# A change to a kernel

A Trainium2 kernel in raw Bass. Each change is traced through the code before it is run; then its result is given, and at the end why.

## The inputs

From the reference program:

~~~python
kernel_name = 'mk_xattn_ffn_d2_seqx_r4_4afe63'
~~~

The reference program's inputs, by name, type and shape:

~~~text
x: float32 [16, 128, 512]
ctx_1024: float32 [16, 128, 256]
fside_BxSx2_0: float32 [16, 128, 2]
L0_xattn_Wq: float32 [512, 2048]
L0_xattn_Wk: float32 [256, 2048]
L0_xattn_Wv: float32 [256, 2048]
L0_xattn_Wo: float32 [2048, 512]
L0_xattn_gq: float32 [128]
L0_xattn_gk: float32 [128]
L0_ffn_W1: float32 [1024, 512]
L0_ffn_b1: float32 [1024]
L0_ffn_W2: float32 [1024, 1024]
L0_ffn_b2: float32 [1024]
L0_ffn_W3: float32 [512, 1024]
L0_ffn_b3: float32 [512]
L1_xattn_Wq: float32 [512, 512]
L1_xattn_Wkv: float32 [256, 1024]
L1_xattn_Wout: float32 [512, 512]
L1_xattn_bout: float32 [512]
L1_ffn_W_q: float32 [512, 128]
L1_ffn_keys: float32 [2, 64, 64]
L1_ffn_down_embed: float32 [1024, 512]
L1_ffn_up_embed: float32 [1024, 512]
L1_ffn_gate_w: float32 [512, 2048]
L1_ffn_up_w: float32 [512, 2048]
L1_ffn_down_w: float32 [2048, 512]
~~~

## The kernel

This version passes the check below. Parts that the changes do not touch are left out, as marked.

~~~python
from contextlib import ExitStack
import concourse.bass as bass
from concourse import mybir
ALU = mybir.AluOpType
ACT = mybir.ActivationFunctionType
AX = mybir.AxisListType
F32 = mybir.dt.float32
F32R = mybir.dt.float32r
I32 = mybir.dt.int32
U32 = mybir.dt.uint32
P = 128
T = 2048
NB = 16
DM = 512
KD = DM // P
CD = 256
KC = CD // P
# ... lines 18 to 20 left out
AHEAD_FROM = 24
# ... lines 22 to 31 left out
def product(pe, out, pairs, first=True, last=True):
    terms = [t for a, b in pairs for t in part_products(a, b)]
    for n, (st, mv) in enumerate(terms):
        mm = pe.matmul(out, st, mv, start=first and n == 0, stop=last and n == len(terms) - 1)
    return mm
# ... lines 37 to 55 left out
def l0_attention(place, sem, bank, ident, ident_in, x, ctxT, wq, wk, wv, wo, gq, gk, x1):
    H, D, HALF, G = 16, 128, 8, 4
    W = HALF * D
    STEPS = 2 * NB
# ... lines 60 to 71 left out
    wqp = [parts(f"wq{g}", [P, KD, G * D]) for g in range(2)]
    wkp = [parts(f"wk{g}", [P, KC, G * D]) for g in range(2)]
    wvp = [parts(f"wv{g}", [P, KC, G * D]) for g in range(2)]
    wop = [parts(f"wo{g}", [P, G, DM]) for g in range(2)]
# ... lines 76 to 82 left out
    q_sb = [sb(f"q_sb{g}", [P, G * D], F32) for g in range(2)]
    k_sb = [sb(f"k_sb{g}", [P, G * D], F32) for g in range(2)]
    v_sb = [sb(f"v_sb{g}", [P, G * D], F32) for g in range(2)]
    qT_sb = [sb(f"qT_sb{g}", [P, G * P], F32) for g in range(2)]
    kT_sb = [sb(f"kT_sb{g}", [P, G * P], F32) for g in range(2)]
    junk = [sb(f"junk{g}", [P, 2 * G, P], mybir.dt.bfloat16) for g in range(2)]
    prob = [sb(f"prob{g}", [P, G, P], F32) for g in range(2)]
    pT_sb = [sb(f"pT_sb{g}", [P, G * P], F32) for g in range(2)]
    oTp = [parts(f"oT{g}", [P, G, P]) for g in range(2)]
# ... lines 92 to 97 left out
    ssq = [sb(f"ssq{g}", [P, 2, G], F32) for g in range(2)]
    rms = [sb(f"rms{g}", [P, 3, 2 * G], F32) for g in range(2)]
    constants = sb("constants", [P, 3, 2 * G], F32)
    mx = [sb(f"mx{g}", [P, 2, G], F32) for g in range(2)]
    den = [sb(f"den{g}", [P, 2, G], F32) for g in range(2)]
    names = """ident_loaded x_loaded ctx_loaded xres_loaded0 xres_loaded1 xres_loaded2 xres_loaded3 xres_loaded4 xres_loaded5
        g_loaded stats_ready ln_eps ln_ready xn_ready xT_turned xT_hi xT_lo ctx_hi ctx_split set eps_added0 eps_added1 stored
        s_turn y_begun y_ready y_added wq0_staged wv_staged wk_staged wq1_staged wo0_staged wo1_staged""".split()
    names += [f"{n}{g}" for g in range(2) for n in """q_made k_made v_made q_copied v_copied q_squared k_squared
# ... lines 107 to 110 left out
    S = {n: sem("a_" + n) for n in names}
    def at(n, s):
        return S[n], s + 1
    def there(s):
        return not isinstance(s, int) or 0 <= s < STEPS
# ... lines 116 to 128 left out
    def staged(n, h):
        raw = LANDS[h][load_of(n)]
        g = int(n[2])
        if load_of(n) != n:
            return raw.rearrange("p (k w) -> p k w", k=KC)[:, :, g * G * D:(g + 1) * G * D]
# ... lines 134 to 148 left out
    FIRST, LOOP0, END0, LOOP1, END1, LAST = -1, 3, NB - 2, NB + 2, AHEAD_FROM, STEPS + 1
# ... lines 150 to 160 left out
    def sync(sp, ahead):
# ... lines 162 to 165 left out
        def load_x(s):
            row = sp.snap((s - NB) * P)
            if not (isinstance(s, int) and s == NB):
                sp.wait_ge(*at("xn_ready", s - 1))
            sp.dma_start(x_in[:], x[bass.ds(row, P), :]).then_inc(S["x_loaded"], 16)
# ... lines 171 to 175 left out
        def store(s):
            row, col = sp.snap((s - NB) * P), sp.snap((s - NB) * DM)
            sp.wait_ge(S["y_added"], s + 1)
            sp.dma_start(x1[bass.ds(row, P), :], xres[:].rearrange("p b d -> p (b d)")[:, bass.ds(col, DM)]).then_inc(S["stored"], 16)
        def step(s, second_half=True, storing=True):
# ... lines 181 to 189 left out
            if second_half and there(s + 2):
                load_x(s + 2)
            if now == STEPS - 1:
# ... lines 193 to 195 left out
            if now is not None and AHEAD_FROM <= now < STEPS - 1:
# ... lines 197 to 213 left out
    def gpsimd(pool, ahead):
        def fetch(n, h, after=()):
            q, k, v, o = (w[h].rearrange("(k p) w -> p k w", p=P) for w in (wq, wk, wv, wo))
            src = {"wq0": q[:, :, 0:G * D], "wq1": q[:, :, G * D:W], "wv": v, "wk": k, "wo0": o[:, 0:G], "wo1": o[:, G:2 * G]}[n]
# ... lines 218 to 230 left out
        def root(s):
            pool.wait_ge(*at("stats_ready", s))
            pool.tensor_tensor(ln_t[:], mv[:, 1:2], constants[:, 2, 0:1], ALU.add).then_inc(S["ln_eps"], 1)
            pool.wait_ge(*at("ln_eps", s))
            pool.tensor_tensor(mv[:, 1:2], ln_t[:], constants[:, 1, 0:1], ALU.pow).then_inc(S["ln_ready"], 1)
        def step(s, roots=False):
            now = s if isinstance(s, int) else None
            if now == FIRST:
                for n in ("wq0", "wk", "wq1", "wv", "wo0", "wo1"):
                    fetch(n, 0)
                for i, value in enumerate((D * EPS, -0.5, EPS)):
                    pool.memset(constants[:, i, :], value).then_inc(S["set"], 1)
                pool.wait_ge(S["set"], 3)
                root(0)
                split_ctx(0)
                root(1)
            if there(s):
                means(s, 0)
            if now is not None and AHEAD_FROM < now < STEPS:
                ahead["gpsimd"](pool, now)
            if now == NB - 1:
                split_lo(pool, "wq0", 1)
                fetch("wq1", 1, after=[("wq0", 2)])
# ... lines 254 to 261 stand in the diff
                root(s + 2)
            if now == 0:
                fetch("wq0", 1, after=[("wq0", 1)])
                fetch("wv", 1, after=[("wk0", 1), ("wk1", 1)])
                fetch("wk", 1, after=[("wv0", 1), ("wv1", 1)])
            if now == NB - 1:
                fetch("wo0", 1, after=[("wk0", 2), ("wk1", 2)])
                fetch("wo1", 1, after=[("wq1", 2)])
        all_steps(pool, step, roots=True)
    def tensor(pe, ahead):
        def turn(out_bank, src, what):
            for j in range(4):
                t = pe.transpose(bank[out_bank][:, j * P:(j + 1) * P], src[:, j * P:(j + 1) * P], ident[:])
            t.then_inc(S[what], 1)
        def turn_x(s):
            if isinstance(s, int) and s == 0:
                pe.wait_ge(S["ident_loaded"], 16)
            pe.wait_ge(*at("xn_ready", s))
            turn(2, xn, "xT_turned")
        def queries(s, g):
            if g == 0:
                pe.wait_ge(*at("xT_lo", s))
            new_weights(pe, s, f"wq{g}")
            pairs = [((xTp[0][:, k, :], xTp[1][:, k, :]), (wqp[g][0][:, k, :], wqp[g][1][:, k, :])) for k in range(KD)]
            product(pe, bank[(7, 3)[g]][:], pairs).then_inc(S[f"q_made{g}"], 1)
        def keys(s, g):
            if isinstance(s, int) and s == 0 and g == 0:
# ... lines 289 to 295 stand in the diff
                if isinstance(s, int) and s == 1:
                    pe.wait_ge(*at("v_copied0", 0))
            else:
                pe.wait_ge(*at("q_copied1", s))
            new_weights(pe, s, f"wv{g}")
            pairs = [((ctxp[0][:, k, :], ctxp[1][:, k, :]), (wvp[g][0][:, k, :], wvp[g][1][:, k, :])) for k in range(KC)]
            product(pe, bank[(6, 3)[g]][:], pairs).then_inc(S[f"v_made{g}"], 1)
        def turn_q(s, g):
            if g == 0:
                pe.wait_ge(*at("q_copied0", s))
            elif there(s - 1):
                pe.wait_ge(*at("y_added", s - 1))
            turn((1, 0)[g], q_sb[g], f"q_turned{g}")
        def turn_k(s, g):
# ... lines 310 to 315 left out
        def score(s, g):
# ... lines 317 to 319 left out
            for j in range(G):
# ... lines 321 to 328 left out
        def mix(s, g):
            pe.wait_ge(*at(f"pT_copied{g}", s))
            if g == 1 and there(s + 1):
                pe.wait_ge(*at("v_copied0", s + 1))
            for j in range(G):
                c = slice(j * P, (j + 1) * P)
                mm = pe.matmul(bank[(0, 6)[g]][:, c], v_sb[g][:, c], pT_sb[g][:, c], start=True, stop=True)
            mm.then_inc(S[f"mixed{g}"], 1)
        def output(s, g):
            pe.wait_ge(*at(f"oT_lo{g}", s))
            new_weights(pe, s, f"wo{g}")
            pairs = [((oTp[g][0][:, j, :], oTp[g][1][:, j, :]), (wop[g][0][:, j, :], wop[g][1][:, j, :])) for j in range(G)]
            mm = product(pe, bank[0][:], pairs, first=g == 0, last=g == 1)
            mm.then_inc(S[("y_begun", "y_ready")[g]], 1)
        def step(s):
            now = s if isinstance(s, int) else None
            if there(s):
# ... lines 346 to 382 stand in the diff
            if there(s + 1) and not (isinstance(s, int) and s == FIRST):
                values(s + 1, 0)
            if there(s):
                turn_p(s, 0)
# ... lines 387 to 396 stand in the diff
            act.wait_ge(*at("xT_turned", s))
            if there(s - 1):
                act.wait_ge(*at("q_made1", s - 1))
            act.activation(flat(xTp[0]), bank[2][:], ACT.Copy).then_inc(S["xT_hi"], 1)
        def split_ctx(s):
            act.wait_ge(S["ctx_loaded"], 16 * (s + 1))
            if there(s - 1):
                act.wait_ge(*at("v_made1", s - 1))
            act.activation(ctxp[0][:], ctx_in[:], ACT.Copy).then_inc(S["ctx_hi"], 1)
        def square_q(s, g):
            act.wait_ge(*at(f"q_copied{g}", s))
            for j in range(G):
                a = act.activation(junk[g][:, j, :], q_sb[g][:, j * D:(j + 1) * D], ACT.Square, accum_out=ssq[g][:, 0, j:j + 1])
            a.then_inc(S[f"q_squared{g}"], 1)
# ... lines 411 to 417 stand in the diff
            act.wait_ge(*at(f"v_made{g}", s))
            act.activation(v_sb[g][:], bank[(6, 3)[g]][:], ACT.Copy).then_inc(S[f"v_copied{g}"], 1)
        def copy_qT(s, g):
            act.wait_ge(*at(f"q_turned{g}", s))
            act.activation(qT_sb[g][:], bank[(1, 0)[g]][:], ACT.Copy).then_inc(S[f"qT_copied{g}"], 1)
        def exps(s, g):
            act.wait_ge(*at(f"bias_ready{g}", s))
            for j in range(G):
                a = act.activation(prob[g][:, j, :], bank[(1, 3)[g]][:, j * P:(j + 1) * P], ACT.Exp,
                                   bias=mx[g][:, 1, j:j + 1], scale=rms[g][:, 0, j:j + 1],
                                   accum_out=den[g][:, 0, j:j + 1])
            a.then_inc(S[f"exped{g}"], 1)
        def split_o(s, g):
            act.wait_ge(*at(f"mixed{g}", s))
            act.activation(flat(oTp[g][0]), bank[(0, 6)[g]][:], ACT.Copy).then_inc(S[f"oT_hi{g}"], 1)
        def step(s):
            now = s if isinstance(s, int) else None
            if there(s - 1):
                split_o(s - 1, 0)
            if there(s) and now != 0:
# ... lines 438 to 447 stand in the diff
            if now is not None and AHEAD_FROM < now <= AHEAD_FROM + 4:
                ahead["split_hi"](act, now - AHEAD_FROM - 1)
            if now == NB - 1:
                split_hi(act, "wq0", 1)
            if now == NB:
# ... lines 453 to 464 stand in the diff
            if now == FIRST:
                split_ctx(0)
                split_hi(act, "wq0", 0)
            if there(s + 1):
                split_xT(s + 1)
            if now == FIRST:
                for n in ("wk0", "wk1", "wq1", "wv0", "wv1"):
                    split_hi(act, n, 0)
            if there(s):
                square_q(s, 1)
            if now == NB - 1:
                split_hi(act, "wk0", 1)
# ... lines 477 to 492 stand in the diff
            if now in (0, NB):
# ... lines 494 to 501 stand in the diff
        chain = [0]
        def then(ins):
            chain[0] = chain[0] + 1
            ins.then_inc(S["s_turn"], 1)
            dve.wait_ge(S["s_turn"], chain[0])
        def statistics(s):
            if isinstance(s, int):
                for i in {0: (0,), 1: (1,), 2: (2,), 4: (3, 4, 5)}.get(s, ()):
                    dve.wait_ge(S[f"xres_loaded{i}"], 16)
            if isinstance(s, int) and s == 1:
                dve.wait_ge(*at("xn_ready", 0))
            then(dve.bn_stats(bn[:], xres[:].rearrange("p b d -> p (b d)")[:, bass.ds(s * DM, DM)]))
            dve.bn_aggr(mv[:], bn[:]).then_inc(S["stats_ready"], 1)
        def layer_norm(s, first_half):
# ... lines 516 to 519 left out
                dve.wait_ge(*at("ln_ready", s))
                dve.tensor_copy(kept, mv[:])
                dve.tensor_scalar(xn[:], xres[:].rearrange("p b d -> p (b d)")[:, bass.ds(s * DM, DM)], mv[:, 0:1], mv[:, 1:2],
                                  ALU.subtract, ALU.mult).then_inc(S["xn_ready"], 1)
            else:
                dve.wait_ge(S["x_loaded"], 16 * (s - NB + 1))
                then(dve.tensor_copy(ln_now[:], kept))
                dve.tensor_scalar(xn[:], x_in[:], ln_now[:, 0:1], ln_now[:, 1:2], ALU.subtract, ALU.mult
                                  ).then_inc(S["xn_ready"], 1)
        def split_xT(s):
            dve.wait_ge(*at("xT_hi", s))
            dve.tensor_tensor(flat(xTp[1]), bank[2][:], flat(xTp[0]), ALU.subtract).then_inc(S["xT_lo"], 1)
        def copy_q(s, g):
            dve.wait_ge(*at(f"q_made{g}", s))
            dve.tensor_copy(q_sb[g][:], bank[(7, 3)[g]][:]).then_inc(S[f"q_copied{g}"], 1)
# ... lines 535 to 541 stand in the diff
            dve.wait_ge(*at(f"k_turned{g}", s))
            dve.tensor_scalar(kT_sb[g][:], bank[(6, 1)[g]][:], gqk[:, 2:3], None, ALU.mult).then_inc(S[f"kT_copied{g}"], 1)
        def maxima(s, g):
            dve.wait_ge(*at(f"scored{g}", s))
            then(dve.tensor_reduce(mx[g][:, 0, :], bank[(1, 3)[g]][:].rearrange("p (h k) -> p h k", h=G),
                                   AX.X, ALU.max))
            dve.scalar_tensor_tensor(mx[g][:, 1, :], mx[g][:, 0, :], -1.0, rms[g][:, 0, 0:G], ALU.mult, ALU.mult
                                     ).then_inc(S[f"bias_ready{g}"], 1)
        def normalise(s, g):
            dve.wait_ge(*at(f"exped{g}", s))
            then(dve.reciprocal(den[g][:, 1, :], den[g][:, 0, :]))
            dve.tensor_tensor(prob[g][:], prob[g][:], den[g][:, 1, :].unsqueeze(2).to_broadcast([P, G, P]),
                              ALU.mult).then_inc(S[f"normed{g}"], 1)
        def copy_pT(s, g):
            dve.wait_ge(*at(f"p_turned{g}", s))
# ... lines 557 to 563 left out
            dve.tensor_tensor(r, r, bank[0][:], ALU.add).then_inc(S["y_added"], 1)
        def step(s, first_half=False):
            now = s if isinstance(s, int) else None
            dve.sem_clear(S["s_turn"])
            chain[0] = 0
            if there(s - 1):
                maxima(s - 1, 1)
            if now == FIRST:
                statistics(0)
            if there(s + 1):
                layer_norm(s + 1, first_half or now == NB - 2)
            if now == FIRST:
                statistics(1)
            if now == 0:
                split_lo(dve, "wv0", 0)
# ... lines 579 to 584 stand in the diff
                split_lo(dve, "wo1", 1)
# ... lines 586 to 618 stand in the diff
                split_xT(s + 1)
            if now == FIRST:
                for n in ("wk0", "wk1", "wq1"):
                    split_lo(dve, n, 0)
            if there(s):
                copy_kT(s, 0)
            if there(s - 1):
                add_y(s - 1)
# ... lines 627 to 633 stand in the diff
            if now in (0, NB):
                split_lo(dve, "wo0", now // NB)
# ... lines 636 to 646 stand in the diff
            if there(s):
                copy_kT(s, 1)
# ... lines 649 to 656 stand in the diff
    HID = 1024
    KH = HID // P
    CH = 512
# ... lines 660 to 666 stand in the diff
                      + " relu0 2 relu1 2 h21_lo 2 b12 .0625 bn .03125 mv .03125 root .03125 constants .03125")
    def sb(name, shape, dtype):
        return place("f_" + name, shape, dtype, spots[name])
    def parts(name, shape):
        return sb(name + "_hi", shape, F32R), sb(name + "_lo", shape, F32R)
    w1p = parts("w1", [P, KD, HID])
    w2p = [parts(f"w2{n}", [P, KH, P]) for n in range(KH)]
    w3p = [parts(f"w3{n}", [P, 2, DM]) for n in range(KH // 2)]
    stage = [sb(f"stage{i}", [P, PIECE], F32) for i in range(2)]
    x_in = [sb(f"x_in{i}", [P, DM], F32) for i in range(2)]
    res = [sb(f"res{i}", [P, DM], F32) for i in range(2)]
    xTp = parts("xT", [P, KD, CH])
    h1p = parts("h1", [P, KH, CH])
    h2p = [parts(f"h2{i}", [P, CH]) for i in range(2)]
    relu = [sb(f"relu{i}", [P, CH], F32) for i in range(2)]
    b12 = sb("b12", [P, 2, KH], F32)
# ... lines 683 to 685 left out
    rooted = sb("root", [P, 2], F32)
# ... lines 687 to 690 left out
    S = {n: sem("f_" + n) for n in names}
    def tile_of(c, j):
        return TPC * c + j + 1
    def hid(c, layer, m):
        return 2 * KH * c + layer * KH + m + 1
# ... lines 696 to 719 left out
    def split_hi(act, i):
        act.wait_ge(S[f"w_first{i}" if i < 2 else f"w_staged{i % 2}"], 16 * max(1, i // 2))
        if ORDER[i] in FREE:
            act.wait_ge(A[FREE[ORDER[i]]], 2 * NB)
        act.activation(home(i, 0), raw(i), ACT.Copy).then_inc(S["w_hi"], 1)
    def split_lo(pool, i):
        pool.wait_ge(S["w_hi"], i + 1)
        pool.tensor_tensor(home(i, 1), raw(i), home(i, 0), ALU.subtract).then_inc(S["w_cut"], 1)
    def load_x(sp, c, j):
        row = sp.snap((c * TPC + j) * P)
        if not (isinstance(c, int) and c == 0 and j < 2):
            sp.wait_ge(S["xT_turned"], tile_of(c, j) - 2)
        sp.dma_start(x_in[j % 2][:], x1[bass.ds(row, P), :]).then_inc(S[f"x_loaded{j % 2}"], 16)
    def kept_in(j, last):
        return x_in[j % 2] if last and j >= 2 else res[j % 2]
    def kept_there(c, j, last):
        if last and j >= 2:
            return S[f"x_loaded{j % 2}"], 16 * (2 * NC + 1)
        return S[f"res_loaded{j % 2}"], 16 * (2 * c + j // 2 + 1)
    def loads_ahead(sp, s):
        if s == AHEAD_FROM:
# ... lines 741 to 754 stand in the diff
            row = sp.snap((c * TPC + j) * P)
            if last and j >= 2:
                sp.wait_ge(S["xT_turned"], tile_of(c, j))
            elif not (first and j < 2):
                sp.wait_ge(S[f"stored{j % 2}"], 16 * (2 * c + j // 2))
            there, _ = kept_there(c, j, last)
            sp.dma_start(kept_in(j, last)[:], x1[bass.ds(row, P), :]).then_inc(there, 16)
        def store(c, j, last=False):
            row = sp.snap((c * TPC + j) * P)
            sp.wait_ge(S["y_added"], tile_of(c, j))
            sp.dma_start(x2[bass.ds(row, P), :], kept_in(j, last)[:]).then_inc(S[f"stored{j % 2}"], 16)
        def step(c, first=False):
            load_res(c, 0, first)
            load_res(c, 1, first)
            for j in range(TPC):
                load_x(sp, c + 1, j)
# ... lines 771 to 774 left out
        sp.wait_ge(A["stored"], 16 * NB)
        sp.dma_start(b3r[:], b3).then_inc(S["b3_loaded"], 16)
        step(0, first=True)
# ... lines 778 to 784 left out
        for j in range(TPC):
            store(NC - 1, j, last=True)
        for i in range(2):
            sp.wait_ge(S[f"stored{i}"], 16 * 2 * NC)
    def root(pool, c, j):
        pool.wait_ge(S["stats_ready"], tile_of(c, j))
        pool.tensor_tensor(rooted[:, j % 2:j % 2 + 1], mv[:, j % 2, 1:2], constants[:, 0:1], ALU.add).then_inc(S["eps_added"], 1)
        pool.wait_ge(S["eps_added"], tile_of(c, j))
        pool.tensor_tensor(mv[:, j % 2, 1:2], rooted[:, j % 2:j % 2 + 1], constants[:, 1:2], ALU.pow).then_inc(S["ln_ready"], 1)
    def gpsimd_ahead(pool, s):
        if s == AHEAD_FROM + 1:
            pool.memset(constants[:, 0:1], EPS).then_inc(S["set"], 1)
            pool.memset(constants[:, 1:2], -0.5).then_inc(S["set"], 1)
        if s <= AHEAD_FROM + 4:
# ... lines 799 to 810 stand in the diff
            pool.tensor_tensor(kept_in(j, last)[:], kept_in(j, last)[:], b3r[:], ALU.add).then_inc(S["bias_added"], 1)
        def step(c, first=False, last=False):
            if not first:
                add_bias(c - 1, 2)
                add_bias(c - 1, 3)
            add_bias(c, 0, last)
            add_bias(c, 1, last)
            if not last and not first:
                for j in range(TPC):
                    root(pool, c + 1, j)
        for i in range(4, len(ORDER)):
            if i in (9, 13):
                root(pool, 1, (i - 9) // 2)
                root(pool, 1, (i - 9) // 2 + 1)
# ... lines 825 to 828 left out
        step(0, first=True)
# ... lines 830 to 835 left out
    def turn_x(pe, c, j):
# ... lines 837 to 842 left out
    def hidden1(pe, c, m):
        first = isinstance(c, int) and c == 0
# ... lines 845 to 851 left out
        pairs = [((w1p[0][:, k, cols], w1p[1][:, k, cols]), (xTp[0][:, k, :], xTp[1][:, k, :])) for k in range(KD)]
        product(pe, bank[HB[m % 2]][:], pairs).then_inc(S["h_made"], 1)
    def tensor(pe, ahead):
        def hidden2(c, m, first):
# ... lines 856 to 858 left out
            for k in range(KH):
# ... lines 860 to 862 left out
                mm = product(pe, bank[HB[m % 2]][:], [pair], first=k == 0, last=k == KH - 1)
            mm.then_inc(S["h_made"], 1)
        def output(c, m, first):
# ... lines 866 to 868 left out
            if m == 0 and first:
                pe.wait_ge(A["y_added"], 2 * NB)
            elif m == 0:
                pe.wait_ge(S["y_added"], tile_of(c, 0) - 1)
            for j in range(TPC):
                rows = slice(j * P, (j + 1) * P)
                mm = product(pe, bank[j][:], [((h2p[m % 2][0][:, rows], h2p[m % 2][1][:, rows]),
                                               (w3p[m // 2][0][:, m % 2, :], w3p[m // 2][1][:, m % 2, :]))], first=m == 0, last=m == KH - 1)
            mm.then_inc(S["y_made"], 1)
        def step(c, first=False, last=False):
            for m in range(BEGUN if first else 0, KH):
                hidden1(pe, c, m)
            for m in range(KH):
# ... lines 882 to 884 left out
                if not last and m in (2, 6):
                    turn_x(pe, c + 1, m // 2 - 1)
                    turn_x(pe, c + 1, m // 2)
                if last:
                    ahead["tensor"](pe, m)
            output(c, KH - 1, first)
        step(0, first=True)
# ... lines 892 to 894 left out
    def split_x_hi(act, c, j):
        act.wait_ge(S["xT_turned"], tile_of(c, j))
        out = xTp[0][:, :, j * P:(j + 1) * P]
        act.activation(out, tile_bank(c, j).rearrange("p (k t) -> p k t", k=KD), ACT.Copy).then_inc(S["xT_hi"], 1)
    def hidden_hi(act, c, layer, m):
        if isinstance(c, int) and c == 0 and m == 0:
            if layer == 0:
                act.wait_ge(S["b12_loaded"], 32)
            else:
                act.wait_ge(A["stored"], 16 * NB)
        act.wait_ge(S["h_made"], hid(c, layer, m))
        if layer == 1 and m >= 2:
            act.wait_ge(S["y_made"], KH * c + m - 1)
        out = h1p[0][:, m, :] if layer == 0 else h2p[m % 2][0][:]
        act.activation(out, bank[HB[m % 2]][:], ACT.Relu, bias=b12[:, layer, m:m + 1]).then_inc(S["h_hi"], 1)
    def scalar(act, ahead):
# ... lines 911 to 917 stand in the diff
                        split_hi(act, i)
                if last:
                    ahead["scalar"](act, 0, m)
            for m in range(KH):
                hidden_hi(act, c, 1, m)
                if first:
                    for i in SLOTS.get((1, m), ()):
                        split_hi(act, i)
                if last:
                    ahead["scalar"](act, 1, m)
                if not last and m in (2, 6):
                    split_x_hi(act, c + 1, m // 2 - 1)
                    split_x_hi(act, c + 1, m // 2)
        step(0, first=True)
# ... lines 932 to 935 left out
    def statistics(dve, c, j):
# ... lines 937 to 943 left out
    def layer_norm(dve, c, j):
# ... lines 945 to 947 left out
    def split_x_lo(dve, c, j):
        dve.wait_ge(S["xT_hi"], tile_of(c, j))
        hi, lo = (p[:, :, j * P:(j + 1) * P] for p in xTp)
        dve.tensor_tensor(lo, tile_bank(c, j).rearrange("p (k t) -> p k t", k=KD), hi, ALU.subtract).then_inc(S["xT_lo"], 1)
    def hidden_lo(dve, c, layer, m):
        if not (isinstance(c, int) and c == 0 and layer == 0 and m < 2):
            dve.wait_ge(S["h_lo"], hid(c, layer, m) - 2)
        hi, lo = (p[:, m, :] if layer == 0 else p[:] for p in (h1p if layer == 0 else h2p[m % 2]))
        dve.wait_ge(S["h_hi"], hid(c, layer, m))
        dve.tensor_scalar(relu[m % 2][:], bank[HB[m % 2]][:], b12[:, layer, m:m + 1], 0.0, ALU.add, ALU.max
                          ).then_inc(S["relu_ready"], 1)
        dve.wait_ge(S["relu_ready"], hid(c, layer, m))
        dve.tensor_tensor(lo, relu[m % 2][:], hi, ALU.subtract).then_inc(S["h_lo"], 1)
    def vector(dve, ahead):
        def add_y(c, j, last=False):
            dve.wait_ge(S["bias_added"], tile_of(c, j))
            dve.wait_ge(S["y_made"], KH * (c + 1))
            dve.tensor_tensor(kept_in(j, last)[:], kept_in(j, last)[:], bank[j][:], ALU.add).then_inc(S["y_added"], 1)
# ... lines 966 to 972 stand in the diff
                if last:
                    ahead["vector"](dve, 0, m)
            for m in range(KH):
                if not last and m in (0, 4):
                    statistics(dve, c + 1, m // 2)
                    statistics(dve, c + 1, m // 2 + 1)
                if not last and m in (1, 5):
                    layer_norm(dve, c + 1, m // 2)
                    layer_norm(dve, c + 1, m // 2 + 1)
                hidden_lo(dve, c, 1, m)
                if not last and m in (2, 6):
                    split_x_lo(dve, c + 1, m // 2 - 1)
                    split_x_lo(dve, c + 1, m // 2)
                if last:
                    ahead["vector"](dve, 1, m)
        step(0, first=True)
# ... lines 989 to 999 left out
    def attention_over(engine):
        engine.wait_ge(S["y_made"], KH)
# ... lines 1002 to 1005 left out
    ahead = {"loads": loads_ahead, "gpsimd": gpsimd_ahead, "root": root, "turn_x": turn_x, "hidden1": hidden1, "split_hi": split_hi,
             "split_x_hi": split_x_hi, "hidden_hi": hidden_hi, "statistics": statistics, "layer_norm": layer_norm,
             "split_x_lo": split_x_lo, "hidden_lo": hidden_lo}
    return over, ahead, {"sync": sync, "gpsimd": gpsimd, "tensor": tensor, "scalar": scalar, "vector": vector}
def l1_attention(place, sem, bank, score_banks, ident, over, x2, ctxT, pos, wq, wkv, wo, bo, wr, keys_in, x3):
    H, D, PAD = 32, 16, 32
    ROT = D // 2
# ... lines 1013 to 1035 left out
    cos2 = sb("cos2", [P, NB, D], F32)
    sin2 = sb("sin2", [P, NB, D], F32)
    cos_now = sb("cos_now", [P, D], F32)
    qk = [sb(f"qk{i}", [P, H, D], F32) for i in range(2)]
    rotA = [sb(f"rotA{i}", [P, H, D], F32) for i in range(2)]
    rotB = [sb(f"rotB{i}", [P, H, D], F32) for i in range(2)]
# ... lines 1042 to 1044 left out
    ones = sb("ones", [P, 3 * D], F32)
# ... lines 1046 to 1062 left out
    loads = """x_loaded0 x_loaded1 x_loaded2 x_loaded3 x_loaded4 x_loaded5 x_loaded6 ctx_loaded pos_loaded bo_loaded w_staged keys_loaded stored""".split()
    names = """w_hi w_cut set pads_set stats_ready ln_eps ln_ready
        xn_ready xT_turned xT_hi xT_lo ctx_hi ctx_lo q_made k_made v_made q_copied k_copied v_copied rotA0 rotA1 rotB0
# ... lines 1066 to 1069 left out
    S = {n: sem("l_" + n) for n in loads + ["cleared"] + names}
# ... lines 1071 to 1087 left out
    def load_x(sp, i):
        tiles = TILES[i]
        sp.dma_start(x_all[:, tiles, :], x2.rearrange("(b p) d -> p b d", p=P)[:, tiles, :]).then_inc(S[f"x_loaded{i}"], 16)
# ... lines 1091 to 1101 left out
    def loads_ahead(sp):
# ... lines 1103 to 1108 left out
        for i in range(4):
            load_x(sp, i)
        load_weights(sp, 2)
        over["hidden_made"](sp, 1, 3)
        load_x(sp, 4)
        over["hidden_made"](sp, 1, 4)
        load_x(sp, 5)
        over["hidden_made"](sp, 1, 7)
        sp.dma_start(bor[:], bo).then_inc(S["bo_loaded"], 16)
    def sync(sp, ahead):
        def store(s):
            row = sp.snap(s * P)
            sp.wait_ge(*at("y_added", s))
            sp.dma_start(x3[bass.ds(row, P), :], x_of(s)).then_inc(S["stored"], 16)
# ... lines 1123 to 1131 left out
        load_x(sp, 6)
# ... lines 1133 to 1136 left out
    def root(pool, s):
        pool.wait_ge(*at("stats_ready", s))
        pool.tensor_tensor(ln_t[:], mv[:, 1:2], constants[:, 0:1], ALU.add).then_inc(S["ln_eps"], 1)
        pool.wait_ge(*at("ln_eps", s))
        pool.tensor_tensor(mv[:, 1:2], ln_t[:], constants[:, 1:2], ALU.pow).then_inc(S["ln_ready"], 1)
# ... lines 1142 to 1144 left out
    def by_cosine(pool, s, i):
# ... lines 1146 to 1149 left out
        pool.tensor_tensor(rotA[i][:], qk[i][:], cos_now[:].unsqueeze(1).to_broadcast([P, H, D]), ALU.mult).then_inc(S[f"rotA{i}"], 1)
# ... lines 1151 to 1161 left out
    def gpsimd_ahead(pool):
# ... lines 1163 to 1168 left out
        for i, value in enumerate((0.0, 1.0, 0.0)):
            pool.memset(ones[:, i * D:(i + 1) * D], value).then_inc(S["pads_set"], 1)
# ... lines 1171 to 1175 left out
        for t in range(2):
            root(pool, t)
        by_cosine(pool, 0, 0)
        by_cosine(pool, 0, 1)
        root(pool, 2)
# ... lines 1181 to 1183 left out
    def gpsimd(pool, ahead):
# ... lines 1185 to 1191 left out
        def step(s):
# ... lines 1193 to 1202 left out
            if there(s + 4):
                root(pool, s + 4)
# ... lines 1205 to 1210 left out
        root(pool, 3)
# ... lines 1212 to 1226 left out
    def project(pe, b, act, kt, wp, cols, what):
        pairs = [((act[0][:, k, :], act[1][:, k, :]), (wp[0][:, k, cols], wp[1][:, k, cols])) for k in range(kt)]
        product(pe, bank[b][:], pairs).then_inc(S[what], 1)
    def x_bank(s):
        return {0: 6, 1: 7}.get(s, 4) if isinstance(s, int) else 4
    def turn_x(pe, s):
# ... lines 1233 to 1247 left out
    def keys(pe, s):
# ... lines 1249 to 1255 left out
        project(pe, 6, ctxp, KC, wkvp, slice(0, DM), "k_made")
# ... lines 1257 to 1274 left out
    def score(pe, s, f):
# ... lines 1276 to 1279 left out
        for t in range(4):
            for j in range(4):
                rows = slice(PAD * j, PAD * j + D)
# ... lines 1283 to 1290 left out
    def score_shifted(pe, s, f):
# ... lines 1292 to 1294 left out
        for t in range(4):
            for j in range(4):
                rows = slice(PAD * j, PAD * j + D + 1)
# ... lines 1298 to 1308 left out
    def sum_up(pe, s):
# ... lines 1310 to 1314 left out
        for f in range(2):
            for j in range(4):
                mm = pe.matmul(bank[6][PAD * j:PAD * (j + 1), :], ones[:, D * (1 - f):D * (3 - f)],
# ... lines 1318 to 1343 left out
    def route_queries(pe, c):
# ... lines 1345 to 1353 left out
        pairs = [((wrp[0][:, k, :], wrp[1][:, k, :]), (yT_of(c, 0, k), yT_of(c, 1, k))) for k in range(KD)]
        product(pe, bank[(5, 4, 5, 1)[c]][:], pairs).then_inc(S["rq_made"], 1)
# ... lines 1356 to 1365 left out
    def tensor_ahead(pe, m):
        if m == 3:
            free_to_use(pe)
            turn_x(pe, 0)
# ... lines 1370 to 1372 left out
        if m == 5:
            turn_x(pe, 1)
# ... lines 1375 to 1379 left out
    def tensor(pe, ahead):
        def step(s):
# ... lines 1382 to 1415 left out
            if there(s + 3):
                turn_x(pe, s + 3)
# ... lines 1418 to 1426 left out
        turn_x(pe, 2)
# ... lines 1428 to 1447 left out
    def copy_qk(act, s, i):
        act.wait_ge(*at(("q_made", "k_made")[i], s))
# ... lines 1450 to 1453 left out
    def copy_v(act, s):
# ... lines 1455 to 1459 left out
        own = v_sb[:].rearrange("p h w -> p (h w)").rearrange("p (g u d) -> p g u d", u=4, d=D)[:, :, 0:4:3, :]
        act.activation(own, bank[5][:].rearrange("p (g f d) -> p g f d", f=2, d=D), ACT.Copy
# ... lines 1462 to 1471 left out
    def exps(act, s, f):
        act.wait_ge(*at(f"shifted{f}", s))
        act.activation(probT[f][:].rearrange("p j t q -> p (j t q)"), score_banks, ACT.Exp, scale=D ** -0.5
# ... lines 1475 to 1603 left out
    def statistics(dve, s):
# ... lines 1605 to 1609 left out
    def layer_norm(dve, s):
# ... lines 1611 to 1614 left out
    def copy_cosines(dve, s):
        if there(s - 1):
            dve.wait_ge(*at("rotA1", s - 1))
        dve.tensor_copy(cos_now[:], cos2[:].rearrange("p b d -> p (b d)")[:, bass.ds(s * D, D)]
# ... lines 1619 to 1623 left out
    def by_sine(dve, s, i):
        dve.wait_ge(*at(("q_copied", "k_copied")[i], s))
        t = sin2[:].rearrange("p b d -> p (b d)")[:, bass.ds(s * D, D)].rearrange("p (r k) -> p r k", k=2)
# ... lines 1627 to 1631 left out
    def rope(dve, s, i):
# ... lines 1633 to 1636 left out
        dve.tensor_tensor(roped[i][:, :, 0:D], rotA[i][:], rotB[i][:], ALU.add).then_inc(S[f"roped{i}"], 1)
    def maxima(dve, s, f):
        dve.wait_ge(*at(f"scored{f}", s))
        m = roped[0][:].rearrange("p (t j) w -> p j t w", j=4)[:, :, 4 * f:4 * f + 4, D]
# ... lines 1641 to 1665 left out
        before = t - 2 if isinstance(t, int) and t > SHORT else t - 1
# ... lines 1667 to 1683 left out
    def vector_ahead(dve, layer, m):
# ... lines 1685 to 1694 left out
        if layer == 1 and m == 2:
            statistics(dve, 0)
            layer_norm(dve, 0)
            statistics(dve, 1)
        if layer == 1 and m == 3:
            x_lo(dve, 0)
            layer_norm(dve, 1)
            statistics(dve, 2)
# ... lines 1703 to 1710 left out
        if layer == 1 and m == 6:
            copy_cosines(dve, 1)
            layer_norm(dve, 2)
            statistics(dve, 3)
        if layer == 1 and m == 7:
            by_sine(dve, 1, 0)
    def vector(dve, ahead):
        def step(s):
# ... lines 1719 to 1734 left out
            if there(s + 3):
                layer_norm(dve, s + 3)
            if there(s + 4):
                statistics(dve, s + 4)
# ... lines 1739 to 1777 left out
    ahead = {"first_load": first_load, "loads": loads_ahead, "gpsimd": gpsimd_ahead, "tensor": tensor_ahead, "scalar": scalar_ahead, "vector": vector_ahead}
    known = {"stored": S["stored"], "s_turn": S["s_turn"], "keys_loaded": S["keys_loaded"], "r_kept": S["r_kept"], "z_ready": S["z_ready"],
# ... lines 1780 to 1782 left out
PAIRS, NC, TPC = INTER // (J * P), T // CH, CH // P
W = J * P
NG, ND = KD * W, J * DM
def l1_mlp_experts(place, sem, bank, before, x3, table, gate, up, down, iota, out):
    TOP, NE, SLOTS, PER = 8, 1024, 6, 2
    STEPS = PAIRS * NC
# ... lines 1789 to 1794 left out
    spots |= spots_of(200, "junk 2 hot 1 row .5 share .5 dot .5 act_of .5 coef .5") | spots_of(206.96875, "iota .03125")
# ... lines 1796 to 1805 left out
    junk = sb("junk", [P, PER, DM], mybir.dt.bfloat16)
# ... lines 1807 to 1812 left out
    which = sb("which", [P, 4, TOP], U32)
# ... lines 1814 to 1828 left out
    S = {n: sem("m_" + n) for n in names}
    S |= {n: before[n] for n in ("stored", "s_turn")}
# ... lines 1831 to 1848 left out
    taken = [[] for _ in range(2 * STEPS)]
    for g in range(GROUPS):
        taken[FIRST + g * (2 * STEPS - FIRST) // GROUPS].append(g)
# ... lines 1852 to 1859 left out
    def sync(sp):
        def load_x(t):
            if t >= 2:
                sp.wait_ge(S["dotted"], (t - 1) * TOP // PER)
            sp.dma_start(x_in[t % 2][:], x3[t * P:(t + 1) * P, :]).then_inc(S[f"x_loaded{t % 2}"], 16)
        load_weights(sp, 1)
        sp.wait_ge(S["stored"], 16 * NB)
        load_x(0)
        load_x(1)
        tiles, pair = 2, 2
        for n in range(2 * STEPS):
# ... lines 1871 to 1873 left out
            if taken[n] and tiles < NB and tile_of(taken[n][-1]) == tiles - 1:
                load_x(tiles)
                tiles += 1
        for t in range(NB):
            sp.wait_ge(S["y_added"], TPC * (PAIRS - 1) * NC + t + 1)
            sp.wait_ge(S["spent"], (t + 1) * TOP // PER)
            sp.dma_start(out[t * P:(t + 1) * P, :], y[:, t, :]).then_inc(S["stored"], 16)
        sp.wait_ge(S["stored"], 2 * 16 * NB)
    def gate_and_up(pe, n, c, slot, j):
# ... lines 1883 to 1889 left out
        product(pe, bank[2 * j][:], [([gate_of(slot, q, k, j) for q in range(2)], xs[k]) for k in range(KD)]
                ).then_inc(S["gate_made"], 1)
        product(pe, bank[2 * j + 1][:], [([up_of(slot, q, k, j) for q in range(2)], xs[k]) for k in range(KD)]
# ... lines 1893 to 1897 left out
    def tensor(pe):
        def down(n, slot, j, first=False):
            pe.wait_ge(S["prod_lo"], J * n + j + 1)
            for b in range(TPC):
# ... lines 1902 to 1904 left out
                mm = product(pe, bank[4 + b][:], [([prodp[j][q][:, rows] for q in range(2)],
# ... lines 1906 to 1930 left out
        down(STEPS - 1, 1, J - 1)
# ... lines 1932 to 1947 left out
    def scalar(act):
# ... lines 1949 to 1961 left out
        for n in range(STEPS):
# ... lines 1963 to 1971 left out
    def gpsimd(pool):
# ... lines 1973 to 1982 left out
        ahead = SLOTS // PER
        for n in range(2 * STEPS):
# ... lines 1985 to 2010 left out
    def vector(dve):
# ... lines 2012 to 2060 left out
        def dots(g):
# ... lines 2062 to 2065 left out
            for k in picks(g):
                slot, lap = (t * TOP + k) % SLOTS, (t * TOP + k) // SLOTS
                dve.wait_ge(S[f"got{slot}"], 16 * (lap + 1))
                d = dve.scalar_tensor_tensor(junk[:, k % PER, :], x_in[t % 2][:], ln[:, 2 * t:2 * t + 1], ring[slot][:, 0:DM],
# ... lines 2070 to 2086 left out
        for n in range(STEPS):
            dve.sem_clear(S["s_turn"])
            chain[0] = 0
            for j in range(J):
                if n:
                    multiply(dve, n, j)
                if j == 0 and n:
                    if n == 1:
                        dve.wait_ge(S["stored"], 16 * NB)
# ... lines 2096 to 2109 left out
        add_y(STEPS - 1)
    ahead = {"first_load": first_load, "tensor": tensor_ahead, "multiplied": multiplied, "scalar": scalar_ahead, "vector": vector_ahead}
# ... lines 2112 to 2120 left out
def build(nc, a, out):
# ... lines 2122 to 2124 left out
    with ExitStack() as top:
# ... lines 2126 to 2134 left out
        bank = [four_banks[:, 512 * i:512 * (i + 1)] for i in range(4)]
# ... lines 2136 to 2143 left out
        free = [s for n, s in done.items() if not n.rstrip("012345").endswith(("loaded", "staged", "stored"))]
# ... lines 2145 to 2225 left out
~~~

## The check

Each version is built for the chip and then run in the instruction-level simulator with its race detector on. The run must end, and the outputs must be finite and agree with the reference within bounds. A version can fail by a data race, a semaphore race, a deadlock, NaN or inf, wrong values, a read of memory that it has not written, or a refusal by the build. The simulator fills memory that was never written with NaN and refuses most reads of bytes that still belong to an earlier tile.

## Change 1, to the kernel above

~~~diff
--- before.py
+++ after.py
@@ -254,8 +254,6 @@
                 split_lo(pool, "wv0", 1)
             if there(s):
                 means(s, 1)
-            if now == STEPS - 1:
-                ahead["root"](pool, 0, 3)
             if now != FIRST and there(s + 1):
                 split_ctx(s + 1)
             if roots and now != FIRST:
@@ -289,7 +287,7 @@
                 pe.wait_ge(*at("ctx_split", 0))
             new_weights(pe, s, f"wk{g}")
             pairs = [((ctxp[0][:, k, :], ctxp[1][:, k, :]), (wkp[g][0][:, k, :], wkp[g][1][:, k, :])) for k in range(KC)]
-            product(pe, bank[(5, 4)[g]][:], pairs).then_inc(S[f"k_made{g}"], 1)
+            product(pe, bank[(4, 5)[g]][:], pairs).then_inc(S[f"k_made{g}"], 1)
         def values(s, g):
             if g == 0:
                 pe.wait_ge(*at("ctx_split", s))
@@ -346,37 +344,39 @@
                 keys(s, 0)
             if there(s + 1):
                 turn_x(s + 1)
-            if now == STEPS - 1:
-                ahead["turn_x"](pe, 0, 0)
             if there(s - 1):
                 output(s - 1, 0)
                 if now == STEPS:
-                    ahead["hidden1"](pe, 0, 0)
+                    ahead["hidden1"](pe, 0, 2)
                 turn_p(s - 1, 1)
             if there(s):
                 keys(s, 1)
             if now == STEPS:
-                ahead["hidden1"](pe, 0, 1)
+                ahead["hidden1"](pe, 0, 3)
             if there(s - 1):
                 mix(s - 1, 1)
-            if now == STEPS - 1:
-                ahead["turn_x"](pe, 0, 1)
             if there(s):
                 queries(s, 1)
+                if now == STEPS - 1:
+                    ahead["turn_x"](pe, 0, 2)
                 turn_k(s, 0)
             if now == STEPS:
-                ahead["hidden1"](pe, 0, 2)
+                ahead["hidden1"](pe, 0, 4)
             if there(s - 1):
                 output(s - 1, 1)
             if there(s):
                 score(s, 0)
+                if now == STEPS - 1:
+                    ahead["turn_x"](pe, 0, 3)
                 if now == 0:
                     values(0, 0)
                 values(s, 1)
             if now == STEPS - 1:
-                ahead["turn_x"](pe, 0, 2)
+                ahead["hidden1"](pe, 0, 0)
             if there(s + 1):
                 queries(s + 1, 0)
+            if now == STEPS - 2:
+                ahead["turn_x"](pe, 0, 0)
             if there(s):
                 turn_q(s, 1)
                 turn_k(s, 1)
@@ -387,10 +387,12 @@
                 score(s, 1)
             if there(s + 1):
                 turn_q(s + 1, 0)
+            if now == STEPS - 2:
+                ahead["turn_x"](pe, 0, 1)
             if there(s):
                 mix(s, 0)
             if now == STEPS - 1:
-                ahead["turn_x"](pe, 0, 3)
+                ahead["hidden1"](pe, 0, 1)
         all_steps(pe, step)
     def scalar(act, ahead):
         def split_xT(s):
@@ -411,7 +413,7 @@
         def square_k(s, g):
             act.wait_ge(*at(f"k_made{g}", s))
             for j in range(G):
-                a = act.activation(junk[g][:, G + j, :], bank[(5, 4)[g]][:, j * D:(j + 1) * D], ACT.Square,
+                a = act.activation(junk[g][:, G + j, :], bank[(4, 5)[g]][:, j * D:(j + 1) * D], ACT.Square,
                                    accum_out=ssq[g][:, 1, j:j + 1])
             a.then_inc(S[f"k_squared{g}"], 1)
         def copy_v(s, g):
@@ -438,10 +440,9 @@
                 copy_v(s, 0)
             if there(s - 1):
                 exps(s - 1, 1)
-            if now == STEPS - 1:
-                ahead["split_x_hi"](act, 0, 0)
             if now == STEPS:
-                ahead["hidden_hi"](act, 0, 0, 0)
+                for m in range(1, 4):
+                    ahead["hidden_hi"](act, 0, 0, m)
             if there(s):
                 square_k(s, 0)
                 copy_qT(s, 0)
@@ -453,12 +454,10 @@
                 split_hi(act, "wv1", 1)
             if there(s - 1):
                 split_o(s - 1, 1)
-            if now == STEPS:
-                ahead["hidden_hi"](act, 0, 0, 1)
             if there(s):
                 square_k(s, 1)
             if now == STEPS - 1:
-                ahead["split_x_hi"](act, 0, 1)
+                ahead["split_x_hi"](act, 0, 2)
                 ahead["split_hi"](act, 4)
             if now == NB - 1:
                 split_hi(act, "wv0", 1)
@@ -477,16 +476,18 @@
                 split_hi(act, "wk1", 1)
             if now in (0, NB):
                 split_hi(act, "wo0", now // NB)
+            if now == STEPS - 1:
+                ahead["split_x_hi"](act, 0, 3)
             if there(s):
                 exps(s, 0)
-            if now == STEPS - 1:
-                ahead["split_x_hi"](act, 0, 2)
             if there(s + 1) and now != FIRST:
                 split_ctx(s + 1)
             if now == 0:
                 copy_v(0, 0)
             if there(s):
                 copy_v(s, 1)
+                if now == STEPS - 2:
+                    ahead["split_x_hi"](act, 0, 0)
                 copy_qT(s, 1)
             if now == NB - 1:
                 split_hi(act, "wq1", 1)
@@ -494,8 +495,10 @@
                 split_hi(act, "wo1", now // NB)
             if there(s + 1):
                 square_q(s + 1, 0)
+            if now == STEPS - 2:
+                ahead["split_x_hi"](act, 0, 1)
             if now == STEPS - 1:
-                ahead["split_x_hi"](act, 0, 3)
+                ahead["hidden_hi"](act, 0, 0, 0)
                 ahead["split_hi"](act, 5)
         all_steps(act, step)
     def vector(dve, ahead):
@@ -535,7 +538,7 @@
         def norm_k(s, g):
             dve.wait_ge(*at(f"rms_ready{g}", s))
             dve.tensor_tensor(k_sb[g][:].rearrange("p (h d) -> p h d", h=G),
-                              bank[(5, 4)[g]][:].rearrange("p (h d) -> p h d", h=G),
+                              bank[(4, 5)[g]][:].rearrange("p (h d) -> p h d", h=G),
                               rms[g][:, 0, G:2 * G].unsqueeze(2).to_broadcast([P, G, D]), ALU.mult
                               ).then_inc(S[f"k_normed{g}"], 1)
         def copy_kT(s, g):
@@ -579,6 +582,8 @@
                 split_lo(dve, "wv1", 0)
             if there(s - 1):
                 split_o(s - 1, 0)
+            if now == STEPS:
+                ahead["hidden_lo"](dve, 0, 0, 0)
             if now == NB:
                 split_lo(dve, "wq1", 1)
             if now == NB + 1:
@@ -586,33 +591,34 @@
             if there(s - 1):
                 normalise(s - 1, 1)
                 copy_pT(s - 1, 1)
-            if now == STEPS - 3:
+            if now == STEPS - 4:
                 ahead["statistics"](dve, 0, 0)
                 ahead["statistics"](dve, 0, 1)
-            if now == STEPS - 2:
+            if now == STEPS - 3:
                 ahead["layer_norm"](dve, 0, 0)
                 ahead["layer_norm"](dve, 0, 1)
             if now == STEPS - 1:
-                ahead["split_x_lo"](dve, 0, 0)
+                ahead["split_x_lo"](dve, 0, 1)
+                ahead["statistics"](dve, 0, 2)
             if now == STEPS:
-                ahead["hidden_lo"](dve, 0, 0, 0)
+                ahead["hidden_lo"](dve, 0, 0, 1)
+                ahead["hidden_lo"](dve, 0, 0, 2)
             if first_half and now != FIRST:
                 statistics(s + 2)
             if there(s):
                 norm_k(s, 0)
             if now == STEPS - 1:
-                ahead["statistics"](dve, 0, 2)
+                ahead["layer_norm"](dve, 0, 2)
+                ahead["statistics"](dve, 0, 3)
             if now == NB:
                 split_lo(dve, "wv1", 1)
             if there(s - 1):
                 split_o(s - 1, 1)
-            if now == STEPS:
-                ahead["hidden_lo"](dve, 0, 0, 1)
             if there(s):
                 copy_q(s, 1)
             if now == STEPS - 1:
-                ahead["split_x_lo"](dve, 0, 1)
-                ahead["layer_norm"](dve, 0, 2)
+                ahead["split_x_lo"](dve, 0, 2)
+                ahead["layer_norm"](dve, 0, 3)
             if now == FIRST:
                 split_lo(dve, "wq0", 0)
             if there(s + 1):
@@ -627,7 +633,7 @@
             if there(s):
                 maxima(s, 0)
             if now == STEPS - 1:
-                ahead["statistics"](dve, 0, 3)
+                ahead["split_x_lo"](dve, 0, 3)
             if now == NB - 1:
                 split_lo(dve, "wk0", 1)
                 split_lo(dve, "wk1", 1)
@@ -636,11 +642,10 @@
             if there(s):
                 norm_k(s, 1)
                 normalise(s, 0)
-            if now == STEPS - 1:
-                ahead["split_x_lo"](dve, 0, 2)
-                ahead["layer_norm"](dve, 0, 3)
             if there(s + 1):
                 copy_q(s + 1, 0)
+            if now == STEPS - 2:
+                ahead["split_x_lo"](dve, 0, 0)
             if now == FIRST:
                 dve.wait_ge(S["g_loaded"], 32)
                 then(dve.scalar_tensor_tensor(gqk[:, 2:3], gqk[:, 0:1], float(D) ** 0.5, gqk[:, 1:2], ALU.mult, ALU.mult))
@@ -649,8 +654,6 @@
                 copy_pT(s, 0)
             if now == 0:
                 split_lo(dve, "wo1", 0)
-            if now == STEPS - 1:
-                ahead["split_x_lo"](dve, 0, 3)
         all_steps(dve, step, first_half=True)
     return S, {"sync": sync, "gpsimd": gpsimd, "tensor": tensor, "scalar": scalar, "vector": vector}
 def l0_ffn(place, sem, bank, ident, A, x1, w1, b1, w2, b2, w3, b3, x2):
@@ -660,7 +663,7 @@
     NC, TPC = T // CH, CH // P
     PIECE = 1024
     HB = (4, 5)
-    BEGUN = 3
+    BEGUN = 5
     spots = spots_of(0, "xT_hi 8 xT_lo 8 h1_hi 16 h1_lo 16 " + " ".join(f"w2{n}_hi 4 w2{n}_lo 4" for n in range(6))
                      + " w1_hi 16 w1_lo 16 stage0 4 stage1 4 x_in0 2 x_in1 2 res0 2 res1 2 b3 2 h20_hi 2 h20_lo 2 h21_hi 2")
     spots |= spots_of(152, "w26_hi 4 w26_lo 4 w27_hi 4 w27_lo 4 " + " ".join(f"w3{n}_hi 4 w3{n}_lo 4" for n in range(4))
@@ -741,14 +744,16 @@
             sp.wait_ge(A["stored"], 16 * 8)
             fetch(sp, 0)
             fetch(sp, 1)
-        if s == AHEAD_FROM + 4:
-            sp.wait_ge(A["stored"], 16 * 12)
+        if s == AHEAD_FROM + 3:
+            sp.wait_ge(A["stored"], 16 * 10)
             load_x(sp, 0, 0)
             load_x(sp, 0, 1)
+        if s == AHEAD_FROM + 4:
             sp.dma_start(b12[:, 0, :], b1).then_inc(S["b12_loaded"], 16)
             sp.dma_start(b12[:, 1, :], b2).then_inc(S["b12_loaded"], 16)
+        if s == 2 * NB - 2:
+            load_x(sp, 0, 2)
         if s == 2 * NB - 1:
-            load_x(sp, 0, 2)
             load_x(sp, 0, 3)
     def sync(sp, ahead):
         def load_res(c, j, first=False, last=False):
@@ -799,12 +804,13 @@
             i = s - AHEAD_FROM - 1
             split_lo(pool, i)
             fetch(pool, i + 2)
-        if s == 2 * NB - 3:
+        if s == 2 * NB - 4:
             pool.wait_ge(S["set"], 2)
             root(pool, 0, 0)
             root(pool, 0, 1)
         if s == 2 * NB - 1:
             root(pool, 0, 2)
+            root(pool, 0, 3)
     def gpsimd(pool, ahead):
         def add_bias(c, j, last=False):
             pool.wait_ge(*kept_there(c, j, last))
@@ -911,7 +917,7 @@
         SLOTS = {(0, 4): (6,), (0, 5): (7,), (0, 7): (8,), (1, 0): (9,), (1, 1): (10,), (1, 2): (11,), (1, 3): (12,),
                  (1, 4): (13,), (1, 5): (14, 15)}
         def step(c, first=False, last=False):
-            for m in range(2 if first else 0, KH):
+            for m in range(4 if first else 0, KH):
                 hidden_hi(act, c, 0, m)
                 if first:
                     for i in SLOTS.get((0, m), ()):
@@ -966,7 +972,7 @@
         def step(c, first=False, last=False):
             dve.sem_clear(S["s_turn"])
             chain[0] = 0
-            for m in range(2 if first else 0, KH):
+            for m in range(3 if first else 0, KH):
                 hidden_lo(dve, c, 0, m)
                 if not first and 2 <= m < 2 + TPC:
                     add_y(c - 1, m - 2)
~~~

### Trace

1. Hunks in order.
 - Pool: `ahead["root"](pool, 0, 3)` leaves attention step 31.
 - Keys, `square_k`, `norm_k`: PSUM banks (5,4) become (4,5).
 - PE: FFN `turn_x` 0 and 1 move to step 30, 2 and 3 to mid-31. `hidden1` 0 and 1 move to step 31, and 2, 3, 4 run in step 32.
 - ACT: `split_x_hi` follows those moves. `hidden_hi` 0 is at the end of 31, and 1 to 3 are in 32.
 - DVE: statistics, `layer_norm`, `split_x_lo` and `hidden_lo` 0 to 2 move earlier.
 - FFN: `BEGUN` is 5. The ACT loop starts at 4, the DVE loop at 3.
 - SP: x loads 0 and 1 move to step 27 with `sp.wait_ge(A["stored"], 16 * 10)`. The b12 loads stay at 28 without a wait, tile 2 loads at 30, tile 3 at 31.
 - Pool roots: 0 and 1 at step 28; 2 and 3 at 31.

2. Bank swap. Writer `product(pe, bank[(4, 5)[g]][:]...)` and readers `square_k` and `norm_k` all use (4,5). The order between one step's readers and the next step's write goes by g, not by bank, so it carries over. Does `turn_p` use 4 or 5? Its lines are left out. The old code ran `hidden1(0,0)` (bank 4) just before `turn_p(31,1)`, and `keys(s,0)` (bank 5) before `turn_p(s-1,1)`, with `norm_k(s,0)` after `copy_pT(s-1,1)`. So `turn_p(.,1)` is in neither. `turn_p(.,0)` cannot be fixed from the print. If it is in bank 5, `hidden1(0,1)` follows `mix(31,0)`, which waits for `pT_copied0`.

3. `hidden1(0,0)` writes bank 4 at step 31 after `score` and `values(31,1)`. Is k0 still there? `norm_k(31,0)` must finish before the k0 transpose feeding `score(31,0)`, earlier on PE. Bank 4 is free of k0. With the old map it would have held k1, so the swap serves this.

4. Step 30, tiles 0 and 1. `turn_x(0,0)` comes after `queries(31,0)`, which waits for `xT_lo` of step 31, so bank 2 and the wq0 use are finished. `turn_x(0,1)` comes after `turn_q(31,0)`, which waits for `q_copied0`, so bank 7 is drained. `tile_bank` is left out, but both placements fit banks 2 and 7. ACT takes tile 0 after `copy_v(30,1)` and tile 1 after `square_q(31,0)`. DVE cuts tile 0 after `copy_q(31,0)`. No backward wait appears.

5. Step 31. Pool runs root 2, then root 3, before `means(31,1)`. Root 3 needs `stats_ready` 4. DVE gives that after `norm_k(31,0)`, which needs only `means(31,0)`, earlier on Pool, and `layer_norm(0,2)`, which needs root 2. Tile 3's load waits for `xT_turned` 2, from step 30. So Pool reaches `means(31,1)`. `turn_x(0,2)` needs `layer_norm(0,2)`, and `turn_x(0,3)` needs `layer_norm(0,3)`, which DVE issues before `maxima(31,0)`. `split_x_hi(0,3)` precedes `exps(31,0)` and needs PE only past `score(31,0)`. No cycle.

6. Step 32.
 - PE: output 0, hidden1 2, turn_p, hidden1 3, mix 1, hidden1 4, output 1.
 - ACT: split_o 0, exps 1, hidden_hi 1, 2, 3, split_o 1.
 - DVE: maxima 1, split_o 0, hidden_lo 0, normalise, copy_pT, hidden_lo 1, 2, split_o 1.
 If hidden1 m waits for `h_lo` m-1 to free its bank, then hidden1 2 needs 1 (before normalise), 3 needs 2 (after copy_pT, whose turn_p is already issued), and 4 needs 3. `hidden_hi` 3 needs `h_made` 4, from hidden1 3. All are met.

7. Handoff to FFN. hidden1 done 0..4, next 5; ACT done 0..3, next 4; DVE done 0..2, next 3. The counts match, and `SLOTS` starts at (0,4), so no weight split is skipped. w1 comes in pieces 0..3, split in steps 25..28, ahead of step 31.

8. Pool root 0 at step 28 needs `set` 2, made at 25, and statistics on DVE at 28, fed by the load at 27. The order is sound.

9. The load gate, `sp.wait_ge(A["stored"], 16 * 10)` at step 27. Each store adds 16 to one semaphore: `.then_inc(S["stored"], 16)`. How many stores has SP issued by then? The passing code waited for 16*8 at step 24 and 16*12 at step 28 on SP, the engine that issues them. To get past these, at least 8 must be issued before 24's wait and 12 before 28's. At one store per step, that is s-16 or more, so step 27 has at least 11 issued. The step's exact placement of `store` is left out; this is an inference from the two waits.

10. Is 160 then a safe level with 11 stores in flight or landed? The Trainium skill (DMA page) says a DMA's 16 increments come from engines that finish independently, that completion is not FIFO per issuing engine, and that when DMAs in flight share a semaphore a wait can pass on the later one's increments. Store 11 can give some or all of its 16 while store 10 lacks the same number, and 160 is reached. Does anything else order store 10 first? `store` waits only for `y_added`, a DVE count, and `load_x(s)` waits for `xn_ready`. Neither waits for a store to land. The old 12 was, on the same inference, the full count, so it had no such substitution.

11. Does the rest of the code respect full counts? `xres_loaded0..5`, `x_loaded0..6`, `w_first0/1` and `stored0/1` are split per flight, and `16 * NB` is the whole. The new 10 stands out. What it guards: `x_in0/1` may overlay `xres` tiles, and x1 rows 0..255 are read back from DRAM, so the ordering matters.

12. b12 loads at 28 lose their own wait but follow step 27's on SP. Their spot against attention's buffers is left out. The f_xT and h1 spots against attention's are also left out. h1 slice 0 is written after `values(31,1)`, when wq, wk and wv have had their last use.

13. Weighing. Banks, engine orders and handoff close as far as printed. The one fault found is step 10: a wait for 160 on `stored` that increments of the eleventh store can meet. It stands on every schedule as a missing order, and it is met at step 27, ahead of any other doubt. The remaining uncertainty is the unseen store placement and whether the detector takes stores of one queue as ordered. The forecast is a semaphore race.

Verdict before the run: it fails with a semaphore race (chance of passing: 42 in 100).

### Result

The version failed with a semaphore race.

~~~text
SemaphoreRace: SP (I-394) waits for semaphore $122 a_stored >= 160, which can be met by SP (I-386) (incremented it to 160) and also by SP (I-392) (incremented it to 176): on hardware the wait may pass after either.
~~~

## Trying a fix

Steps 9 and 10 found this fault: the wait a_stored >= 160 (I-394) is the new `16 * 10` at step 27, the store reaching 160 is I-386, and I-392 is the eleventh, reaching 176. The wait must demand all eleven stores issued before it.

~~~diff
--- before.py
+++ after.py
@@ -746,5 +746,5 @@
             fetch(sp, 1)
         if s == AHEAD_FROM + 3:
-            sp.wait_ge(A["stored"], 16 * 10)
+            sp.wait_ge(A["stored"], 16 * 11)
             load_x(sp, 0, 0)
             load_x(sp, 0, 1)
~~~

At 176 every increment issued before the wait is counted, and the twelfth store is ordered after it, so no substitution remains. The wait covers the ten stores asked for before and one more, already issued, so it should not deadlock. The passing waits of 8 at step 24 and 12 at step 28 fit the same count. The remaining risk is a second fault among the earlier FFN writes, whose overlay on attention's buffers and whose PSUM banks are left out. Chance of passing: 84 in 100.

The patched version passed the check.

The pass confirms that 176 leaves no other way to meet this wait, and that no second fault stood behind it in the simulator; the patched version was not run on a chip. It cures the fault and keeps the whole change. It gives up the overlap of the two x loads with the eleventh store. The forecast's remark on overlays and PSUM banks rested on left-out lines. The print shows no other place to mend.

## Why change 1 failed

The rule that decides the case is that an increment which a wait did not count is safe when it is ordered after the wait, or after the increments that the wait counted; otherwise, as here, it may meet the wait in place of a counted one. The eleventh store's increments are neither: that store is issued before the wait, and nothing makes it wait for the tenth to land. That it may meet this wait comes from the message, and the Trainium skill's DMA page agrees. Before the change, the gate at step 28 asked for all twelve stores issued by then.

On a chip the wait could pass early, by that page. The x1 rows 0 to 255 that `load_x` reads belong to the first two stores. By the same count of one store per step, the wait for `16 * 8` at step 24 is a full count, so those rows had landed before this gate. Whether data would suffer therefore depends on the space under `x_in0` and `x_in1`, and the address map is left out. Actual harm is not run.

The trace in hindsight. The forecast was right. Steps 9 and 10 decided it. Step 9 inferred at least eleven issued at step 27 from the neighbouring gates, with the placement of `store` left out; the message bears that out, and its two counts fit exactly eleven. Step 10's view that 12 was a full count is consistent with one store per step. Step 11 went too far where it gave the reading back of x1 rows 0 to 255 as a reason that this order matters: on the same count, the wait at step 24 already covers those rows. Steps 2, 4, 6 and 12 rested on left-out lines (`turn_p`, `tile_bank`, bank waits, address spots). The patched version passes with the same bank swap, orders and b12 loads, which settles those doubts for the simulator only. The failure itself answers step 13's doubt for this case: the detector does not take the increments of these two stores of one queue as ordered.

To carry over. When a wait on a semaphore shared by several DMAs moves to another step, count the DMAs issued on it before the wait. Where each adds 16, a threshold of 16 times that count is safe if every other DMA on the semaphore is ordered after the wait. A lower multiple of 16 is safe if each DMA that it leaves out is ordered after the wait or after the increments that it counts; otherwise that DMA's increments may meet it, as here.
